# A change to a kernel

A Trainium2 kernel in raw Bass. Each change is traced through the code before it is run; then its result is given, and at the end why.

## The inputs

From the reference program:

~~~python
kernel_name = 'mk_seq_postln_d1_jaxref_r4_c45933'
_drawn_inputs = setup_inputs
def setup_inputs(seed: int=0):
    np.random.seed(seed)
    _w = jnp.asarray
    def _L0_attn_setup():
        import jax, jax.numpy as jnp
        import numpy as np
        K_FACTOR = 0.5
        key = jax.random.key(seed)
        k1, k2, k3, k4 = jax.random.split(key, 4)
        B, S, H, I = (1, 512, 1024, 2752)
        x = jax.random.normal(k1, (B, S, H), dtype=jnp.float32)
        w_gate = jax.random.normal(k2, (I, H), dtype=jnp.float32) * 0.02
        w_up = jax.random.normal(k3, (I, H), dtype=jnp.float32) * 0.02
        w_down = jax.random.normal(k4, (H, I), dtype=jnp.float32) * 0.02
        return {'x': x, 'w_gate': w_gate, 'w_up': w_up, 'w_down': w_down}
    _L0_attn_in = _L0_attn_setup()
    def _L0_ffn_setup():
        import jax, jax.numpy as jnp
        import numpy as np
        LORA_SCALING = 1.0 / 2.0
        def _qlora_linear(x, wq, A, B):
            w = jnp.tile(wq, (1, 4))
            base = x @ w.T
            lora = x @ A.T @ B.T
            return base + lora * LORA_SCALING
        key = jax.random.key(seed)
        ks = jax.random.split(key, 10)
        d, h, r = (1024, 2752, 2)
        return {'x': jax.random.normal(ks[0], (16, 1, d), dtype=jnp.float32), 'w1q': jax.random.normal(ks[1], (h, d // 4), dtype=jnp.float32) * 0.02, 'a1': jax.random.normal(ks[2], (r, d), dtype=jnp.float32) * 0.02, 'b1': jax.random.normal(ks[3], (h, r), dtype=jnp.float32) * 0.02, 'w3q': jax.random.normal(ks[4], (h, d // 4), dtype=jnp.float32) * 0.02, 'a3': jax.random.normal(ks[5], (r, d), dtype=jnp.float32) * 0.02, 'b3': jax.random.normal(ks[6], (h, r), dtype=jnp.float32) * 0.02, 'w2q': jax.random.normal(ks[7], (d, h // 4), dtype=jnp.float32) * 0.02, 'a2': jax.random.normal(ks[8], (r, h), dtype=jnp.float32) * 0.02, 'b2': jax.random.normal(ks[9], (d, r), dtype=jnp.float32) * 0.02}
    _L0_ffn_in = _L0_ffn_setup()
    _d = {'L0_attn_x': _L0_attn_in['x'], 'L0_attn_w_gate': _L0_attn_in['w_gate'], 'L0_attn_w_up': _L0_attn_in['w_up'], 'L0_attn_w_down': _L0_attn_in['w_down'], 'L0_ffn_w1q': _L0_ffn_in['w1q'], 'L0_ffn_a1': _L0_ffn_in['a1'], 'L0_ffn_b1': _L0_ffn_in['b1'], 'L0_ffn_w3q': _L0_ffn_in['w3q'], 'L0_ffn_a3': _L0_ffn_in['a3'], 'L0_ffn_b3': _L0_ffn_in['b3'], 'L0_ffn_w2q': _L0_ffn_in['w2q'], 'L0_ffn_a2': _L0_ffn_in['a2'], 'L0_ffn_b2': _L0_ffn_in['b2']}
    _x0 = _d['L0_attn_x']
    _d['L0_attn_x'] = jax.random.normal(jax.random.fold_in(jax.random.key(seed), 1), (2, 1024, 1024), dtype=_x0.dtype)
    del _x0
    return _d
def setup_inputs(seed=0):
    import zlib
    import numpy as np
    out = dict(_drawn_inputs(seed))
    spreads = {}
    factors = {'L0_ffn_a1': 8.0,
     'L0_ffn_b1': 8.0,
     'L0_ffn_a3': 8.0,
     'L0_ffn_b3': 8.0,
     'L0_ffn_a2': 8.0,
     'L0_ffn_b2': 8.0}
    for name, (base, spread) in spreads.items():
        noise = np.random.default_rng([zlib.crc32(name.encode()), seed]).standard_normal(out[name].shape)
        drawn = base * np.exp(spread * noise) if base else spread * noise
        out[name] = jnp.asarray(drawn.astype(out[name].dtype))
    for name, factor in factors.items():
        out[name] = (out[name] * factor).astype(out[name].dtype)
    return out
~~~

## The kernel

This version passes the check below. Parts that the changes do not touch are left out, as marked.

~~~python
from contextlib import ExitStack
import concourse.bass as bass
from concourse import mybir
F32 = mybir.dt.float32
F32R = mybir.dt.float32r
I8 = mybir.dt.int8
I16 = mybir.dt.int16
I32 = mybir.dt.int32
ALU = mybir.AluOpType
ACT = mybir.ActivationFunctionType
AX = mybir.AxisListType
RMAX = bass.bass_isa.ReduceOp.max
P = 128
TOK, H, I = 2048, 1024, 2752
TB = 512
NB = TOK // TB
NT = TB // P
KH = H // P
CW = 344
NJ = I // CW
KEEP_FROM = I // 2
NC = -(-I // P)
LASTC = I - (NC - 1) * P
# ... lines 24 to 32 stand in the diff
KQ = HQ // P
IQ = I // Q4
CQ = -(-IQ // P)
LASTQ = IQ - (CQ - 1) * P
R = 2
# ... lines 38 to 44 stand in the diff
    return P if c < CQ - 1 else LASTQ
class Steps:
    def __init__(self, eng, sem):
        self.eng, self.sem, self.base, self.n, self.outer = eng, sem, 0, 0, []
    def mark(self, ins):
        ins.then_inc(self.sem, 1)
        self.n += 1
        return self
    def done(self):
        self.eng.wait_ge(self.sem, self.base + self.n)
    def done_apart(self, passed):
        self.done()
        self.eng.sem_inc(passed, 1)
    def loop(self, i, per):
        self.outer.append((self.base, self.n))
        self.base, self.n = self.base + self.n + i * per, 0
    def end(self, per, count):
        assert self.n == per, (self.n, per)
        base, n = self.outer.pop()
        self.base, self.n = base, n + per * count
def program(nc, xT, xtok, wg, wu, wd, w13, w13t, w2, a13, a2, b1, b3, b2, out):
    x1 = nc.dram_tensor("x1", (NB, P, NT, H), F32, kind="Internal").ap()
    with ExitStack() as ctx:
        def sem(name):
            return ctx.enter_context(nc.semaphore(name))
# ... lines 70 to 74 left out
        at = {"next": start}
        def sb(name, shape, dt, size, offset=None):
            n = size
            for d in shape[1:]:
                n *= d
            o = at["next"] if offset is None else offset
            if offset is None:
                at["next"] = -(-(o + n) // 32) * 32
                assert at["next"] <= start + room, (name, at["next"] - start)
            at[name] = o
            return nc.alloc_sbuf_tensor_at(name, shape, dt, offset=o)
        v = sb("v", [P, NT, I], F32, 4)
        hTh = sb("hTh", [P, NC, TB], F32R, 4)
# ... lines 88 to 102 stand in the diff
        hc = sb("hc", [P, 2, NT], F32, 4)
        le = sb("le", [P, 2, NT], F32, 4)
        qa = sb("qa", [P, 2, NT], F32, 4)
        qb = sb("qb", [P, 2, NT], F32, 4)
# ... lines 107 to 113 stand in the diff
        bad = sb("bad", [P, 1], F32, 4)
        flag = sb("flag", [P, 1], F32, 4)
# ... lines 116 to 124 left out
        over = {"at": at["v"]}
# ... lines 126 to 132 left out
        w2h = put("w2h", [P, CQ, H], F32R)
        b13 = put("b13", [P, I], F32R)
        b2s = put("b2s", [P, H], F32R)
        a2s = put("a2s", [P, Q4, CQ, 2 * R], F32R)
        a2raw = put("a2raw", [P, Q4, CQ, R], F32)
        a13s = put("a13s", [P, KH, 2 * R], F32)
        keep = put("keep", [P, 2], F32)
        t2s = put("t2s", [P, TB], F32R)
# ... lines 141 to 151 stand in the diff
        xsl = put("xsl", [P, KQ, TB], F32R)
        lg = put("lg", [P, TB], F32R)
        lu = put("lu", [P, TB], F32R)
        th = put("th", [P, TB], F32R)
        tl = put("tl", [P, TB], F32R)
# ... lines 157 to 163 left out
        over["at"] = over_bt
        braw = put("braw", [P, I + H], F32)
        over["at"] = at["wh"]
        hqh = put("hqh", [P, CQ, TB], F32R)
# ... lines 168 to 174 stand in the diff
        t_done, t_hi, t_lo = sem("t_done"), sem("t_hi"), sem("t_lo")
        d_done, d_evac = sem("d_done"), sem("d_evac")
        probe, signs = sem("probe"), sem("signs")
        bad_ready, flag_ready = sem("bad_ready"), sem("flag_ready")
        x_in, ve_ready, rstd_ready, nb_ready, norm_done, x1_out = (
            sem("x_in"), sem("ve_ready"), sem("rstd_ready"), sem("nb_ready"), sem("norm_done"), sem("x1_out"))
        xa_in = [sem(f"xa_in{i}") for i in range(2)]
        small_in, b_zero, b_in, b_ready, a_ready, keep_ready = (
            sem("small_in"), sem("b_zero"), sem("b_in"), sem("b_ready"), sem("a_ready"), sem("keep_ready"))
        l_fold = sem("l_fold")
        x1t_done, x1t_ready, t1_done, l_ready = sem("x1t_done"), sem("x1t_ready"), sem("t1_done"), sem("l_ready")
        gg_done, uu_done, s_done, h_done, f_done = (
            sem("gg_done"), sem("uu_done"), sem("s_done"), sem("h_done"), sem("f_done"))
# ... lines 188 to 201 stand in the diff
            return base - 4 + min(i, 2) + 1 if i < 4 else base + i - 4 + 1
        def free_u(i, base, first):
            if first or i >= 4:
                return base + i - 4 + 1
# ... lines 206 to 250 stand in the diff
                for c0, n in ((0, CQ - 1), (CQ - 1, 1)):
                    rows = rows_of(c0)
                    sp.dma_start(a2raw[0:rows, q, c0:c0 + n, :],
                                 a2[q * IQ + c0 * P:q * IQ + c0 * P + n * rows, :].rearrange("(c p) r -> p c r", p=rows))\
                        .then_inc(small_in, 16)
            sp.wait_ge(b_zero, 1)
            for g in range(3):
                for i, (src, c0) in enumerate(((b1, 0), (b3, 0), (b2, I), (b2, I))):
                    r0 = 32 * g + R * (i % 2)
                    sp.dma_start(braw[r0:r0 + R, c0:c0 + src.shape[1]], src).then_inc(b_in, 16)
            def load_xa(b):
                sp.wait_ge(x1_out, 16 * NT * (b + 1))
# ... lines 263 to 285 stand in the diff
            load_xa(0)
            load_13(0, range(1, CQ))
            load_y(0)
            with sp.Fori(1, NB) as b:
# ... lines 290 to 293 left out
            sp.wait_ge(out_done, 16 * NT * NB)
        @block.gpsimd
        def _(pool):
# ... lines 297 to 299 left out
                                    pattern=[[-1, P]], channel_multiplier=1).then_inc(consts, 1)
            nc.gpsimd.iota(iota8[:], pattern=[[1, 8]], base=0, channel_multiplier=0,
# ... lines 302 to 323 stand in the diff
                for d in range(4):
                    one(base + ND - 4 + d, d, P if d < 2 else LASTC)
            def flagged(b):
                pool.wait_ge(bad_ready, b + 1)
                pool.sem_inc(passed_pool, 1)
                nc.gpsimd.partition_all_reduce(flag[:, 0:1], bad[:, 0:1], P, RMAX).then_inc(flag_ready, 1)
# ... lines 330 to 351 stand in the diff
            nc.gpsimd.affine_select(out=keep[:, 0:1], in_=keep[:, 0:1], compare_op=ALU.is_ge, fill=0.0, base=R - 1,
                                    pattern=[[0, 1]], channel_multiplier=-1).then_inc(keep_ready, 1)
            nc.gpsimd.affine_select(out=keep[:, 1:2], in_=keep[:, 1:2], compare_op=ALU.is_ge, fill=0.0, base=-R,
                                    pattern=[[0, 1]], channel_multiplier=1).then_inc(keep_ready, 1)
            pool.wait_ge(pe_used, USED2)
            nc.gpsimd.memset(braw[0:LR, :], 0.0).then_inc(b_zero, 1)
            for i, z in enumerate((lg, lu, t2s)):
# ... lines 359 to 365 stand in the diff
                    pool.wait_ge(hh_done, STEPS * b + m + 1)
                    nc.gpsimd.tensor_tensor(h2l[0:rows, m % 2, :], h2[0:rows, m % 2, :],
                                            h2h[0:rows, m % 2, :].bitcast(F32), ALU.subtract).then_inc(hl_done, 1)
                def low_q(c):
                    rows = rows_of(c)
                    pool.wait_ge(qh_done, CQ * b + c + 1)
                    nc.gpsimd.tensor_tensor(hql[0:rows, c, :], fold[0:rows, :], hqh[0:rows, c, :].bitcast(F32),
                                            ALU.subtract).then_inc(ql_done, 1)
# ... lines 374 to 390 left out
            steps_2(NB - 1, True)
            inv_std(2 * NB - 1)
# ... lines 393 to 443 stand in the diff
                        for h in range(2):
                            st.done()
# ... lines 446 to 465 stand in the diff
                    act.wait_ge(t_done, NC * b + c + 1)
                    if c == 0:
                        act.wait_ge(x1_out, 16 * NT * b)
                    nc.scalar.copy(hTh[0:rows, c, :], banks[c % 8][0:rows, :]).then_inc(t_hi, 1)
            def norm(b1, n, dst, sent):
                act.wait_ge(nb_ready, n + 1)
                for t in range(NT):
                    nc.scalar.activation(y[:, t, :], y[:, t, :], ACT.Identity, scale=rstd[:, t:t + 1],
                                         bias=nbias[:, t:t + 1]).then_inc(norm_done, 1)
                for t in range(NT):
# ... lines 476 to 525 stand in the diff
                    act.wait_ge(t1_done, NT * b + t)
                    act.wait_ge(l_fold, NT * b + t)
                for i in range(2):
                    nc.scalar.copy(x1T[:, 4 * i:4 * i + 4, :].rearrange("p k t -> p (k t)"), banks[5 + i][:, :])\
                        .then_inc(x1t_ready, 1)
            def steps_2(b, last):
                def high_h(m):
# ... lines 533 to 536 left out
                    nc.scalar.copy(h2h[0:rows, m % 2, :], h2[0:rows, m % 2, :]).then_inc(hh_done, 1)
                def high_q(c):
                    rows = rows_of(c)
                    act.wait_ge(f_done, CQ * b + c + 1)
                    nc.scalar.copy(hqh[0:rows, c, :], fold[0:rows, :]).then_inc(qh_done, 1)
# ... lines 542 to 563 left out
            nc.scalar.mul(b13[0:LR, :], braw[0:LR, 0:I], LORA).then_inc(b_ready, 1)
            nc.scalar.mul(b2s[0:LR, :], braw[0:LR, I:I + H], LORA).then_inc(b_ready, 1)
# ... lines 566 to 573 left out
        def _(dve):
# ... lines 575 to 578 left out
            dve.sem_inc(g_freed, 8)
            dve.sem_inc(u_freed, 8)
# ... lines 581 to 583 left out
            def take_gate(b):
                with dve.Fori(0, NJ // 2) as jj:
                    st.loop(jj, 16)
                    for q in range(2):
                        for t in range(NT):
                            dve.wait_ge(g_freed, 8 + 4 * NJ * b + 8 * jj + 4 * q + t + 1)
# ... lines 590 to 599 left out
            def count(b, r):
# ... lines 601 to 605 left out
                dve.wait_ge(signs, ROUNDS * b + r + 1)
# ... lines 607 to 612 left out
            def search(b):
# ... lines 614 to 620 left out
                for r in range(ROUNDS):
# ... lines 622 to 638 left out
                    step(V.tensor_tensor(qa[:, 0, :], qa[:, 0, :], qb[:, 1, :], ALU.mult))
# ... lines 640 to 648 stand in the diff
                        st.done_apart(passed_dve)
                        step(V.max(out=cand[:, 8 * c:8 * c + 8], in_=scr[:]))
                    st.done_apart(passed_dve)
                    step(V.max(out=top8[:], in_=cand[:]))
# ... lines 653 to 663 left out
                dve.sem_inc(passed_dve, 1)
# ... lines 665 to 667 left out
                with dve.Else():
                    dve.sem_inc(exact_s, EXACT)
# ... lines 670 to 760 left out
            def turned(b):
                for c in range(NC):
                    rows = P if c < NC - 1 else LASTC
                    dve.wait_ge(t_hi, NC * b + c + 1)
                    V.tensor_tensor(hTl[0:rows, c, :], banks[c % 8][0:rows, :], hTh[0:rows, c, :].bitcast(F32),
                                    ALU.subtract).then_inc(t_lo, 1)
# ... lines 767 to 775 left out
            with dve.Fori(1, NB) as b:
# ... lines 777 to 780 left out
                used = used_base(b, False)
# ... lines 782 to 820 left out
            def steps_2(b):
                for m in range(STEPS):
# ... lines 823 to 832 left out
                    if q == 1:
                        if c:
                            dve.wait_ge(ql_done, CQ * b + c)
                        step(V.tensor_tensor(fold[0:rows, :], h2[0:rows, 0, :], h2[0:rows, 1, :], ALU.add))
                    elif q > 1:
                        st.done()
                        ins = V.tensor_tensor(fold[0:rows, :], fold[0:rows, :], h2[0:rows, m % 2, :], ALU.add)
                        if q == 3:
                            ins.then_inc(f_done, 1)
                            dve.wait_ge(f_done, CQ * b + c + 1)
# ... lines 843 to 864 left out
            V.scalar_tensor_tensor(out=b13[64:LR, :], in0=braw[64:LR, 0:I], scalar=LORA,
                                   in1=b13[64:LR, :].bitcast(F32), op0=ALU.mult, op1=ALU.subtract).then_inc(b_ready, 1)
            V.scalar_tensor_tensor(out=b2s[64:LR, :], in0=braw[64:LR, I:I + H], scalar=LORA,
                                   in1=b2s[64:LR, :].bitcast(F32), op0=ALU.mult, op1=ALU.subtract).then_inc(b_ready, 1)
# ... lines 869 to 888 left out
        def _(pe):
            pe.wait_ge(consts, 2)
            def three(dst, ah, al, bh, bl, start, stop):
# ... lines 892 to 902 stand in the diff
                                    if k == 0:
                                        pe.wait_ge(freed, 4 * NJ * b + 8 * jj + 4 * q + t + 1)
                                    tt = slice(t * P, (t + 1) * P)
                                    ins = three(banks[4 * q + t][:, 0:CW], xTh[:, k, tt], xTl[:, k, tt], wh[:, w],
                                                wl[:, w], k == 0, k == KH - 1)
                                    if k == KH - 1 and t < NT - 1:
                                        ins.then_inc(done, 1)
                            ins.then_inc(pe_used, 1)
            def down(b1, base):
                for c in range(NC):
                    rows = P if c < NC - 1 else LASTC
                    for n in range(2):
                        d = 2 * c + n
                        pe.wait_ge(lo_done, base + d + 1)
                        w = slice((d % 4) * 512, (d % 4 + 1) * 512)
                        for t in range(NT):
                            tt = slice(t * P, (t + 1) * P)
                            ins = three(banks[2 * t + n][:, :], hTh[0:rows, c, tt], hTl[0:rows, c, tt],
                                        wh[0:rows, w], wl[0:rows, w], c == 0, c == NC - 1)
                            if c == NC - 1 and t < NT - 1:
                                ins.then_inc(d_done, 1)
                        ins.then_inc(pe_used, 1)
            def turn(b):
                pe.wait_ge(u_freed, 8 + 4 * NJ * (b + 1))
                for c in range(NC):
                    rows = P if c < NC - 1 else LASTC
                    if c >= 8:
                        pe.wait_ge(t_lo, NC * b + c - 8 + 1)
                        pe.sem_inc(passed_pe, 1)
                    for t in range(NT):
# ... lines 933 to 956 stand in the diff
                    pe.wait_ge(x1t_ready, 2 * (NT * b + t))
                for k in range(KH):
# ... lines 959 to 961 left out
            def low_rank(b, t):
                pe.wait_ge(x1t_ready, 2 * (NT * b + t + 1))
                if t == 0:
                    pe.sem_inc(passed_pe, 1)
                for k in range(KH):
                    ins = nc.tensor.matmul(banks[7][0:2 * R, t * P:(t + 1) * P], a13s[:, k, :], x1T[:, k, :],
# ... lines 968 to 974 stand in the diff
                    rows = rows_of(c)
                    pe.wait_ge(hl_done, STEPS * b + m + 1)
                    pe.sem_inc(passed_pe, 1)
                    w = a2s[0:rows, q, c, :]
                    i1 = nc.tensor.matmul(banks[4][0:2 * R, :], w, h2h[0:rows, m % 2, :], start=m == 0, stop=False)
                    if frees:
                        i1.then_inc(pe_used, 4)
                    nc.tensor.matmul(banks[4][0:2 * R, :], w, h2l[0:rows, m % 2, :], start=False,
                                     stop=m == STEPS - 1).then_inc(t2_done, 1)
                for m in range(STEPS):
                    c, q = m // Q4, m % Q4
                    rows = rows_of(c)
                    if q == 0:
                        pe.wait_ge(lo_done, base + 4 * c + 4)
                        pe.sem_inc(passed_pe, 1)
                    for i, (low_x, done) in enumerate(((lg, gg_done), (lu, uu_done))):
                        dst = banks[2 * (m % 2) + i][0:rows, :]
                        if m >= 2:
                            pe.wait_ge((s_done, h_done)[i], STEPS * b + m - 1)
                            pe.sem_inc(passed_pe, 1)
# ... lines 995 to 998 left out
                        nc.tensor.matmul(dst, b13[0:LR, mm], low_x[0:LR, :], start=False, stop=True).then_inc(done, 1)
# ... lines 1000 to 1003 left out
            def down_2(b, t):
                if t == 0:
                    pe.wait_ge(ql_done, CQ * (b + 1))
                    pe.sem_inc(passed_pe, 1)
                elif t >= 2:
                    pe.wait_ge(e_evac, 2 * NT * b + 2 * (t - 1))
                    pe.sem_inc(passed_pe, 1)
                tt = slice(t * P, (t + 1) * P)
                for n in range(2):
                    dst, w = banks[2 * (t % 2) + n][:, :], slice(n * 512, (n + 1) * 512)
# ... lines 1014 to 1017 left out
                    if t == 0 and n == 0:
                        pe.wait_ge(t2_ready, b + 1)
                        pe.sem_inc(passed_pe, 1)
                    nc.tensor.matmul(dst, t2s[0:LR, tt], b2s[0:LR, w], start=False, stop=True).then_inc(e_done, 1)
# ... lines 1022 to 1024 left out
                turn_x(0, t)
                low_rank(0, t)
# ... lines 1027 to 1033 stand in the diff
                    turn_x(b + 1, t)
                    down_2(b, t)
# ... lines 1036 to 1039 left out
def kernel(L0_attn_x, L0_attn_w_gate, L0_attn_w_up, L0_attn_w_down, L0_ffn_w1q, L0_ffn_a1, L0_ffn_b1, L0_ffn_w3q,
# ... lines 1041 to 1045 left out
    xT = np.ascontiguousarray(x.reshape(NB, TB, KH, P).transpose(0, 3, 2, 1)).reshape(NB, P, KH * TB)
# ... lines 1047 to 1052 left out
    w13 = np.ascontiguousarray(full.transpose(2, 0, 4, 5, 1, 3)).reshape(CQ - 1, 2, KQ, P, Q4 * P)
    w13t = np.ascontiguousarray(w[:, :, (CQ - 1) * P:].transpose(0, 3, 4, 1, 2)).reshape(2, KQ, P, Q4 * LASTQ)
    a13 = np.concatenate([np.asarray(L0_ffn_a1), np.asarray(L0_ffn_a3)]).reshape(2 * R, KH, P)
    def turned(a):
        return np.ascontiguousarray(np.asarray(a).T)
# ... lines 1058 to 1067 left out
~~~

## The check

Each version is built for the chip and then run in the instruction-level simulator with its race detector on. The run must end, and the outputs must be finite and agree with the reference within bounds. A version can fail by a data race, a semaphore race, a deadlock, NaN or inf, wrong values, a read of memory that it has not written, or a refusal by the build. The simulator fills memory that was never written with NaN and refuses most reads of bytes that still belong to an earlier tile.

## Change 1, to the kernel above

~~~diff
--- before.py
+++ after.py
@@ -24,9 +24,7 @@
 ROUNDS = 6
 BIG = 1.0e30
 EPS = 1e-5
-NX, NG, ND, NU = KH, NJ * KH // 2, 2 * NC, NJ * KH // 2
-RAW0 = NX + NG + NU
-RAWB = NX + NG + ND + NU
+NG, ND, NU = NJ * KH // 2, 2 * NC, NJ * KH // 2
 USED0, USEDB = NG + NU, NG + ND + NU
 Q4 = 4
 HQ = H // Q4
@@ -38,7 +36,6 @@
 LORA = 0.5
 STEPS = CQ * Q4
 LR = 96
-RAW2 = RAW0 + RAWB * (NB - 1) + ND
 NW2, NW13 = 2 * CQ, 4 * CQ
 USED2 = USED0 + USEDB * (NB - 1) + ND
 def rows_of(c):
@@ -88,15 +85,16 @@
         hTl = sb("hTl", [P, NC, TB], F32R, 4)
         xTh = sb("xTh", [P, KH, TB], F32R, 4)
         xTl = sb("xTl", [P, KH, TB], F32R, 4)
-        raw = sb("raw", [P, 2, 2 * CW], F32, 4)
         wh = sb("wh", [P, 8 * CW], F32R, 4)
         wl = sb("wl", [P, 8 * CW], F32R, 4)
+        x_in_place = sb("x_in_place", [P, KH, TB], F32, 4, offset=at["xTl"])
+        w_in_place = sb("w_in_place", [P, 8 * CW], F32, 4, offset=at["wl"])
         sgn = sb("sgn", [P, NT, I], I8, 1)
         junkd = sb("junkd", [P, I], I8, 1)
         junka = sb("junka", [P, I // 2], I8, 1)
         ident = sb("ident", [P, P], F32, 4)
         y = sb("y", [P, NT, H], F32, 4, offset=at["hTh"])
-        scr = sb("scr", [P, I // 4], F32, 4, offset=at["junkd"])
+        scr = sb("scr", [P, I // 2], F32, 4)
         mags = sb("mags", [P, NT, NJ], F32, 4)
         tc = sb("tc", [P, 2, NT], F32, 4)
         lc = sb("lc", [P, 2, NT], F32, 4)
@@ -107,7 +105,7 @@
         negt = sb("negt", [P, NT], F32, 4)
         ssum = sb("ssum", [P, 2, 2], F32, 4)
         sadd = sb("sadd", [P, 2], F32, 4)
-        cand = sb("cand", [P, 32], F32, 4)
+        cand = sb("cand", [P, 16], F32, 4)
         top8 = sb("top8", [P, 8], F32, 4)
         pick = sb("pick", [P, 8], F32, 4)
         iota8 = sb("iota8", [P, 8], F32, 4)
@@ -141,11 +139,13 @@
         assert over["at"] <= at["hTh"]
         over["at"] = at["xTh"]
         w2l = put("w2l", [P, CQ, H], F32R)
+        w2_in_place = sb("w2_in_place", [P, CQ, H], F32, 4, offset=at["w2l"])
         xa = put("xa", [P, 2, H], F32)
-        assert over["at"] <= at["raw"]
+        assert over["at"] <= at["wh"]
         over["at"] = at["hTh"] + NT * H * 4
         w13h = put("w13h", [P, 8, 512], F32R)
         w13l = put("w13l", [P, 8, 512], F32R)
+        w13_in_place = sb("w13_in_place", [P, 8, 512], F32, 4, offset=at["w13l"])
         x1T = put("x1T", [P, KH, P], F32)
         xf = put("xf", [P, KQ, P], F32)
         xsh = put("xsh", [P, KQ, TB], F32R)
@@ -168,7 +168,11 @@
         hql = put("hql", [P, CQ, TB], F32R)
         assert over["at"] <= at["junkd"]
         banks = [bank(f"bank{i}") for i in range(8)]
-        raw_in = [sem(f"raw_in{i}") for i in range(2)]
+        raw_in = [sem(f"raw_in{i}") for i in range(4)]
+        x_raw = [sem(f"x_raw{i}") for i in range(KH)]
+        x_hi, x_lo = sem("x_hi"), sem("x_lo")
+        w2_raw = [sem(f"w2_raw{i}") for i in range(NW2)]
+        w2_hi, w2_lo = sem("w2_hi"), sem("w2_lo")
         hi_done, lo_done, pe_used = sem("hi_done"), sem("lo_done"), sem("pe_used")
         g_done, g_freed = sem("g_done"), sem("g_freed")
         u_done, u_freed = sem("u_done"), sem("u_freed")
@@ -188,14 +192,15 @@
         hh_done, hl_done, t2_done, t2_ready = sem("hh_done"), sem("hl_done"), sem("t2_done"), sem("t2_ready")
         qh_done, ql_done, e_done, e_evac, y_in, out_done = (
             sem("qh_done"), sem("ql_done"), sem("e_done"), sem("e_evac"), sem("y_in"), sem("out_done"))
-        passed_dve, passed_pool, passed_pe = sem("passed_dve"), sem("passed_pool"), sem("passed_pe")
+        passed_dve, passed_pool, passed_pe, passed_sp = (
+            sem("passed_dve"), sem("passed_pool"), sem("passed_pe"), sem("passed_sp"))
         exact_s = sem("exact_s")
         consts, dve_s, act_s, pool_s = sem("consts"), sem("dve_s"), sem("act_s"), sem("pool_s")
         block = ctx.enter_context(nc.Block())
-        def raw_base(b, first):
-            return 0 if first else RAW0 + RAWB * (b - 1)
         def used_base(b, first):
             return 0 if first else USED0 + USEDB * (b - 1)
+        def landed(base, i):
+            return 4 * base + 16 * (i // 4) + 16
         def free_g(i, b, first):
             return (used_base(b, first) + i - 4 + 1) if (i >= 4 or not first) else None
         def free_d(i, base):
@@ -206,45 +211,69 @@
             return base - 4 + min(i + 1, 3) + 1
         @block.sync
         def _(sp):
-            def load(n, slot, src, width):
-                if n is not None:
-                    sp.wait_ge(lo_done, n - 1)
-                sp.dma_start(raw[0:src.shape[0], slot, 0:width], src).then_inc(raw_in[slot], 16)
-            def load_x(b, base, first):
-                for k in range(NX):
-                    load(None if first and k < 2 else base + k, k % 2, xT[bass.ds(b, 1), :, k * TB:(k + 1) * TB]
-                         .rearrange("o p n -> (o p) n"), TB)
+            def load(slot, dst, src, free):
+                if free is not None:
+                    sp.wait_ge(pe_used, free)
+                sp.sem_inc(passed_sp, 1)
+                sp.dma_start(dst, src).then_inc(raw_in[slot], 16)
+            def load_gu_piece(w, chunk, i, free):
+                c, s = i % 4 * 2 * CW, slice(i % 4 * 2 * CW, (i % 4 + 1) * 2 * CW)
+                load(i % 4, w_in_place[:, s],
+                     w[bass.ds(chunk, 1), :, c:c + 2 * CW].rearrange("o p n -> (o p) n"), free)
+            def load_head(b, base, first):
+                for i in range(4):
+                    for k in (2 * i, 2 * i + 1):
+                        if not first:
+                            sp.wait_ge(pe_used, base - 4 + i + 1)
+                        sp.sem_inc(passed_sp, 1)
+                        sp.dma_start(x_in_place[:, k, :], xT[bass.ds(b, 1), :, k * TB:(k + 1) * TB]
+                                     .rearrange("o p n -> (o p) n")).then_inc(x_raw[k], 16)
+                    load_gu_piece(wg, 0, i, None if first else base - 4 + i + 1)
             def load_gu(w, base):
-                with sp.Fori(0, NJ // 2) as jj:
-                    for i in range(8):
-                        c = (i % 4) * 2 * CW
-                        load(base + 8 * jj + i, i % 2,
-                             w[bass.ds(2 * jj + i // 4, 1), :, c:c + 2 * CW].rearrange("o p n -> (o p) n"), 2 * CW)
-            def load_d(base):
-                with sp.Fori(0, NC - 1) as c:
-                    for n in range(2):
-                        load(base + 2 * c + n, n, wd[bass.ds(c * P, P), n * 512:(n + 1) * 512], 512)
-                for n in range(2):
-                    load(base + 2 * (NC - 1) + n, n, wd[(NC - 1) * P:I, n * 512:(n + 1) * 512], 512)
+                with sp.Fori(0, NJ // 2 - 1) as jj:
+                    for i in range(4, 12):
+                        load_gu_piece(w, 2 * jj + i // 4, i, base + 8 * jj + i - 3)
+                for i in range(NG - 4, NG):
+                    load_gu_piece(w, NJ - 1, i, base + i - 3)
+            def load_u(base, first):
+                for i in range(4):
+                    load_gu_piece(wu, 0, i, free_u(i, base, first))
+                load_gu(wu, base)
+            def load_d(base, between=None):
+                def piece(c, d, free, rows=P):
+                    s = slice(d % 4 * 512, (d % 4 + 1) * 512)
+                    load(d % 4, w_in_place[0:rows, s], wd[bass.ds(c * P, rows), d % 2 * 512:(d % 2 + 1) * 512], free)
+                for d in range(4):
+                    piece(d // 2, d, free_d(d, base))
+                if between is not None:
+                    between()
+                with sp.Fori(1, ND // 4 - 1) as g:
+                    for d in range(4):
+                        piece(2 * g + d // 2, d, base + 4 * g + d - 3)
+                for d in range(ND - 4, ND):
+                    piece(d // 2, d, base + d - 3, P if d < ND - 2 else LASTC)
             def x_tiles(b1, used):
                 sp.wait_ge(pe_used, used)
+                sp.sem_inc(passed_sp, 1)
                 sp.dma_start(y[:, :, :], xtok[bass.ds(b1, 1), :, :, :].rearrange("o p t h -> (o p) t h"))\
                     .then_inc(x_in, 16)
-            load_x(0, 0, True)
-            load_gu(wg, NX)
-            load_gu(wu, NX + NG)
+            load_head(0, 0, True)
+            load_gu(wg, 0)
+            load_u(NG, True)
             with sp.Fori(1, NB) as b:
-                base = raw_base(b, False)
-                load_x(b, base, False)
-                load_gu(wg, base + NX)
-                load_d(base + NX + NG)
-                x_tiles(b - 1, used_base(b, False) + NG + 16)
-                load_gu(wu, base + NX + NG + ND)
-            load_d(raw_base(NB, False))
+                base = used_base(b, False)
+                load_head(b, base, False)
+                load_gu(wg, base)
+                load_d(base + NG)
+                x_tiles(b - 1, base + NG + 16)
+                load_u(base + NG + ND, False)
+            def load_w2():
+                for d in range(NW2):
+                    rows = rows_of(d // 2)
+                    sp.dma_start(w2_in_place[0:rows, d // 2, (d % 2) * 512:(d % 2 + 1) * 512],
+                                 w2[d // 2 * P:d // 2 * P + rows, (d % 2) * 512:(d % 2 + 1) * 512]).then_inc(w2_raw[d], 16)
+            load_d(used_base(NB, False), load_w2)
             x_tiles(NB - 1, used_base(NB, False) + 16)
-            for d in range(NW2):
-                rows = rows_of(d // 2)
-                load(RAW2 + d, d % 2, w2[d // 2 * P:d // 2 * P + rows, (d % 2) * 512:(d % 2 + 1) * 512], 512)
             sp.wait_ge(t_done, NC * NB)
             sp.dma_start(a13s[:, :, :], a13).then_inc(small_in, 16)
             for q in range(Q4):
@@ -263,23 +292,33 @@
                 for t in range(NT):
                     if t >= 2 or not (isinstance(b, int) and b == 0):
                         sp.wait_ge(x1t_done, NT * b + t - 1)
+                    sp.sem_inc(passed_sp, 1)
                     sp.dma_start(xa[:, t % 2, :], x1[bass.ds(b, 1), :, t, :].rearrange("o p h -> (o p) h"))\
                         .then_inc(xa_in[t % 2], 16)
             def load_13(b, chunks):
-                base = RAW2 + NW2 + NW13 * b
+                base = USED2 + NW13 * b
                 for c in chunks:
+                    first = isinstance(b, int) and b == 0
                     for i in range(4):
                         w, k = i // 2, i % 2
-                        if c < CQ - 1:
-                            load(base + 4 * c + i, i % 2, w13[c, w, k], 512)
+                        s, m = (c % 2) * 4 + i, Q4 * rows_of(c)
+                        if first and c < 2:
+                            sp.wait_ge(pe_used, USED2)
                         else:
-                            load(base + 4 * c + i, i % 2, w13t[w, k], Q4 * LASTQ)
+                            sp.wait_ge(pe_used, base + 4 * (c - 1))
+                        if not (first and c == 0):
+                            sp.sem_inc(passed_sp, 1)
+                            sp.wait_ge(hi_done, base + 4 * (c - 1) + i + 1)
+                        sp.sem_inc(passed_sp, 1)
+                        sp.dma_start(w13_in_place[:, s, 0:m], w13[c, w, k] if c < CQ - 1 else w13t[w, k])\
+                            .then_inc(raw_in[i], 16)
             def load_y(b):
                 sp.wait_ge(x1_out, 16 * NT * NB)
                 if isinstance(b, int) and b == 0:
                     pass
                 else:
                     sp.wait_ge(out_done, 16 * NT * b)
+                sp.sem_inc(passed_sp, 1)
                 sp.dma_start(y[:, :, :], x1[bass.ds(b, 1), :, :, :].rearrange("o p t h -> (o p) t h"))\
                     .then_inc(y_in, 16)
             load_13(0, (0,))
@@ -302,22 +341,30 @@
                            allow_small_or_imprecise_dtypes=True).then_inc(consts, 1)
             nc.gpsimd.memset(mhalf[:], -0.5).then_inc(pool_s, 1)
             pool.wait_ge(pool_s, 2)
-            def low(n, slot, hi, lo, width, rows=P):
+            def less(hi, lo, landed, done):
+                nc.gpsimd.tensor_tensor(lo, landed, hi.bitcast(F32), ALU.subtract).then_inc(done, 1)
+            def low(n, hi, lo, landed):
                 pool.wait_ge(hi_done, n + 1)
-                nc.gpsimd.tensor_tensor(lo, raw[0:rows, slot, 0:width], hi.bitcast(F32), ALU.subtract)\
-                    .then_inc(lo_done, 1)
-            def low_x(base):
-                for k in range(NX):
-                    low(base + k, k % 2, xTh[:, k, :], xTl[:, k, :], TB)
-            def low_gu(base):
-                with pool.Fori(0, NJ // 2) as jj:
+                less(hi, lo, landed, lo_done)
+            def low_gu_piece(n, i):
+                s = slice((i % 4) * 2 * CW, (i % 4 + 1) * 2 * CW)
+                low(n, wh[:, s], wl[:, s], w_in_place[:, s])
+            def low_head(b, base):
+                for i in range(4):
+                    for k in (2 * i, 2 * i + 1):
+                        pool.wait_ge(x_hi, KH * b + k + 1)
+                        less(xTh[:, k, :], xTl[:, k, :], x_in_place[:, k, :], x_lo)
+                    low_gu_piece(base + i, i)
+            def low_gu(base, given=0):
+                for i in range(given, 8):
+                    low_gu_piece(base + i, i)
+                with pool.Fori(1, NJ // 2) as jj:
                     for i in range(8):
-                        s = slice((i % 4) * 2 * CW, (i % 4 + 1) * 2 * CW)
-                        low(base + 8 * jj + i, i % 2, wh[:, s], wl[:, s], 2 * CW)
+                        low_gu_piece(base + 8 * jj + i, i)
             def low_d(base):
                 def one(n, d, rows):
                     s = slice((d % 4) * 512, (d % 4 + 1) * 512)
-                    low(n, d % 2, wh[0:rows, s], wl[0:rows, s], 512, rows)
+                    low(n, wh[0:rows, s], wl[0:rows, s], w_in_place[0:rows, s])
                 with pool.Fori(0, NC // 2 - 1) as c:
                     for d in range(4):
                         one(base + 4 * c + d, d, P)
@@ -330,22 +377,27 @@
             def inv_std(b1):
                 pool.wait_ge(ve_ready, b1 + 1)
                 nc.gpsimd.tensor_tensor(rstd[:], ve[:], mhalf[:], ALU.pow).then_inc(rstd_ready, 1)
-            low_x(0)
-            low_gu(NX)
+            low_head(0, 0)
+            low_gu(0, 4)
+            for i in range(8):
+                low_gu_piece(NG + i, i)
             flagged(0)
-            low_gu(NX + NG)
+            with pool.Fori(1, NJ // 2) as jj:
+                for i in range(8):
+                    low_gu_piece(NG + 8 * jj + i, i)
             with pool.Fori(1, NB) as b:
-                base = raw_base(b, False)
-                low_x(base)
-                low_gu(base + NX)
-                low_d(base + NX + NG)
+                base = used_base(b, False)
+                low_head(b, base)
+                low_gu(base, 4)
+                low_d(base + NG)
                 flagged(b)
                 inv_std(b - 1)
-                low_gu(base + NX + NG + ND)
-            low_d(raw_base(NB, False))
+                low_gu(base + NG + ND)
+            low_d(used_base(NB, False))
             for d in range(NW2):
                 c, s, rows = d // 2, slice((d % 2) * 512, (d % 2 + 1) * 512), rows_of(d // 2)
-                low(RAW2 + d, d % 2, w2h[0:rows, c, s], w2l[0:rows, c, s], 512, rows)
+                pool.wait_ge(w2_hi, d + 1)
+                less(w2h[0:rows, c, s], w2l[0:rows, c, s], w2_in_place[0:rows, c, s], w2_lo)
             inv_std(NB - 1)
             nc.gpsimd.memset(keep[:], 1.0).then_inc(pool_s, 1)
             pool.wait_ge(pool_s, 3)
@@ -359,7 +411,7 @@
                 nc.gpsimd.memset(z[0:LR, :].bitcast(F32), 0.0).then_inc(keep_ready, 1)
             def low_13(b, c, i):
                 s, m = (c % 2) * 4 + i, Q4 * rows_of(c)
-                low(RAW2 + NW2 + NW13 * b + 4 * c + i, i % 2, w13h[:, s, 0:m], w13l[:, s, 0:m], m)
+                low(USED2 + NW13 * b + 4 * c + i, w13h[:, s, 0:m], w13l[:, s, 0:m], w13_in_place[:, s, 0:m])
             def steps_2(b, last):
                 def low_h(m):
                     rows = rows_of(m // Q4)
@@ -393,51 +445,43 @@
         @block.scalar
         def _(act):
             st = Steps(act, act_s)
-            def high(n, slot, hi, width, free, rows=P):
-                act.wait_ge(raw_in[slot], n[0])
-                if free is not None:
-                    act.wait_ge(pe_used, free)
-                nc.scalar.copy(hi, raw[0:rows, slot, 0:width]).then_inc(hi_done, 1)
-            def landed(base, i):
-                return [base * 8 + 16 * (i // 2) + 16]
-            def high_x(base, b, first):
-                for k in range(NX):
-                    free = None if first else used_base(b, False) - 4 + k // 2 + 1
-                    high(landed(base, k), k % 2, xTh[:, k, :], TB, free)
-            def high_gu(base, jbase, i, free):
+            def high(count, slot, hi, piece):
+                act.wait_ge(raw_in[slot], count)
+                nc.scalar.copy(hi, piece).then_inc(hi_done, 1)
+            def high_gu_piece(count, i):
                 s = slice((i % 4) * 2 * CW, (i % 4 + 1) * 2 * CW)
-                high(landed(base, i + jbase * 0), i % 2, wh[:, s], 2 * CW, free)
-            def high_d(base, d, used, rows=P):
+                high(count, i % 4, wh[:, s], w_in_place[:, s])
+            def high_d(base, d):
+                rows = P if d < ND - 2 else LASTC
                 s = slice((d % 4) * 512, (d % 4 + 1) * 512)
-                high(landed(base, d), d % 2, wh[0:(P if d < ND - 2 else LASTC), s], 512, free_d(d, used),
-                     P if d < ND - 2 else LASTC)
-            def evac(b, j, p, ubase):
+                high(landed(base, d), d % 4, wh[0:rows, s], w_in_place[0:rows, s])
+            def head(b, base):
+                for i in range(4):
+                    for k in (2 * i, 2 * i + 1):
+                        act.wait_ge(x_raw[k], 16 * b + 16)
+                        nc.scalar.copy(xTh[:, k, :], x_in_place[:, k, :]).then_inc(x_hi, 1)
+                    high_gu_piece(landed(base, i), i)
+            def evac(b, j, p, base):
                 for t in range(NT):
                     if t < NT - 1:
                         act.wait_ge(g_done, 3 * NJ * b + 3 * j + t + 1)
                     else:
-                        act.wait_ge(pe_used, ubase + 4 * j + 4)
+                        act.wait_ge(pe_used, base + 4 * j + 4)
                     nc.scalar.activation(v[:, t, bass.ds(j * CW, CW)], banks[4 * p + t][:, 0:CW], ACT.Silu)\
                         .then_inc(g_freed, 1)
-            def gate(b, base, ubase, first):
-                for i in range(4):
-                    high(landed(base, i), i % 2, wh[:, i * 2 * CW:(i + 1) * 2 * CW], 2 * CW,
-                         None if first else ubase - 4 + i + 1)
+            def gate(b, base, first):
                 if not first:
                     act.wait_ge(t_done, NC * b)
                 def ahead(jj, q):
-                    for i in range(4):
-                        n = 4 * (q + 1) + i
-                        high([base * 8 + 64 * jj + 16 * (n // 2) + 16], i % 2,
-                             wh[:, i * 2 * CW:(i + 1) * 2 * CW], 2 * CW, ubase + 8 * jj + n - 4 + 1)
+                    for i in range(4 * q + 4, 4 * q + 8):
+                        high_gu_piece(landed(base + 8 * jj, i), i)
                 with act.Fori(0, NJ // 2 - 1) as jj:
                     for q in range(2):
                         ahead(jj, q)
-                        evac(b, 2 * jj + q, q, ubase)
+                        evac(b, 2 * jj + q, q, base)
                 ahead(NJ // 2 - 1, 0)
-                evac(b, NJ - 2, 0, ubase)
-                return lambda: evac(b, NJ - 1, 1, ubase)
-            def search(b, pieces):
+                evac(b, NJ - 2, 0, base)
+            def search(b, piece):
                 for r in range(ROUNDS):
                     act.wait_ge(probe, ROUNDS * b + r + 1)
                     for t in (2, 3):
@@ -446,20 +490,17 @@
                             ins = nc.scalar.activation(junka[:, :], v[:, t, h * (I // 2):(h + 1) * (I // 2)], ACT.Sign,
                                                        bias=negt[:, t:t + 1], accum_out=ssum[:, t - 2, h:h + 1])
                             st.mark(ins)
+                            if t == 2 or h == 0:
+                                piece()
                     st.done()
                     act.sem_inc(signs, 1)
-                    pieces(r)
-            def up(base, ubase, first, lead):
-                for i in range(4):
-                    if i >= lead:
-                        high(landed(base, i), i % 2, wh[:, i * 2 * CW:(i + 1) * 2 * CW], 2 * CW,
-                             free_u(i, ubase, first))
-                for i in range(4, 8):
-                    high(landed(base, i), i % 2, wh[:, (i - 4) * 2 * CW:(i - 3) * 2 * CW], 2 * CW, ubase + i - 3)
+                    piece()
+            def up(base, given):
+                for i in range(given, 8):
+                    high_gu_piece(landed(base, i), i)
                 with act.Fori(1, NJ // 2) as jj:
                     for i in range(8):
-                        high([base * 8 + 64 * jj + 16 * (i // 2) + 16], i % 2,
-                             wh[:, (i % 4) * 2 * CW:(i % 4 + 1) * 2 * CW], 2 * CW, ubase + 8 * jj + i - 3)
+                        high_gu_piece(landed(base + 8 * jj, i), i)
             def turned(b):
                 for c in range(NC):
                     rows = P if c < NC - 1 else LASTC
@@ -476,50 +517,47 @@
                     act.wait_ge(norm_done, NT * n + t + 1)
                     act.dma_start(dst[bass.ds(b1, 1), :, t, :].rearrange("o p h -> (o p) h"), y[:, t, :])\
                         .then_inc(sent, 16)
-            high_x(0, 0, True)
-            tail = gate(0, NX, 0, True)
-            tail()
-            search(0, lambda r: None)
-            up(NX + NG, NG, True, 0)
+            head(0, 0)
+            gate(0, 0, True)
+            for i in range(4):
+                high_gu_piece(landed(NG, i), i)
+            evac(0, NJ - 1, 1, 0)
+            ahead_u = list(range(4, 8))
+            search(0, lambda: ahead_u and high_gu_piece(landed(NG, ahead_u[0]), ahead_u.pop(0)))
+            up(NG, 8)
+            def block_1(b, last):
+                base = used_base(b, False)
+                gate(b, base, False)
+                for d in range(4):
+                    high_d(base + NG, d)
+                evac(b, NJ - 1, 1, base)
+                ahead_d = list(range(4, ND))
+                search(b, lambda: high_d(base + NG, ahead_d.pop(0)))
+                for d in ahead_d:
+                    high_d(base + NG, d)
+                up(base + NG + ND, 0)
+                norm(b - 1, b - 1, x1, x1_out)
+                if not last:
+                    head(b + 1, base + USEDB)
+                turned(b)
+            head(1, USED0)
             turned(0)
-            with act.Fori(1, NB) as b:
-                base, used = raw_base(b, False), used_base(b, False)
+            with act.Fori(1, NB - 1) as b:
                 st.loop(b - 1, 4 * ROUNDS)
-                high_x(base, b, False)
-                tail = gate(b, base + NX, used, False)
-                dbase = base + NX + NG
-                for d in range(4):
-                    high_d(dbase, d, used + NG)
-                tail()
-                given = [4]
-                def pieces(r):
-                    for _ in range(5):
-                        high_d(dbase, given[0], used + NG)
-                        given[0] += 1
-                search(b, pieces)
-                while given[0] < ND:
-                    high_d(dbase, given[0], used + NG)
-                    given[0] += 1
-                up(base + NX + NG + ND, used + NG + ND, False, 0)
-                norm(b - 1, b - 1, x1, x1_out)
-                turned(b)
-                st.end(4 * ROUNDS, NB - 1)
+                block_1(b, False)
+                st.end(4 * ROUNDS, NB - 2)
+            block_1(NB - 1, True)
             for d in range(ND):
-                high_d(raw_base(NB, False), d, used_base(NB, False))
+                high_d(used_base(NB, False), d)
+            act.wait_ge(t_done, NC * NB)
             for d in range(NW2):
                 c, s, rows = d // 2, slice((d % 2) * 512, (d % 2 + 1) * 512), rows_of(d // 2)
-                if d == 0:
-                    act.wait_ge(t_done, NC * NB)
-                high([RAW2 * 8 + 16 * (d // 2) + 16], d % 2, w2h[0:rows, c, s], 512, None, rows)
+                act.wait_ge(w2_raw[d], 16)
+                nc.scalar.copy(w2h[0:rows, c, s], w2_in_place[0:rows, c, s]).then_inc(w2_hi, 1)
             norm(NB - 1, NB - 1, x1, x1_out)
             def high_13(b, c, i):
                 s, m = (c % 2) * 4 + i, Q4 * rows_of(c)
-                n = NW2 + NW13 * b + 4 * c + i
-                if isinstance(b, int) and b == 0 and c < 2:
-                    free = USED2
-                else:
-                    free = USED2 + NW13 * b + 4 * (c - 1)
-                high([RAW2 * 8 + (NW2 + NW13 * b + 4 * c) * 8 + 16 * (i // 2) + 16], i % 2, w13h[:, s, 0:m], m, free)
+                high(4 * (USED2 + NW13 * b) + 16 * (c + 1), i, w13h[:, s, 0:m], w13_in_place[:, s, 0:m])
             def turned_x(b, t):
                 act.wait_ge(x1t_done, NT * b + t + 1)
                 if not (isinstance(b, int) and b == 0 and t == 0):
@@ -640,9 +678,9 @@
                     st.done()
                     step(V.tensor_tensor(tc[:, 0, :], qa[:, 0, :], lc[:, 0, :], ALU.add))
                 step(V.tensor_scalar(qa[:, 0, :], hc[:, 1, :], -(KEEP_FROM + 1.0), None, ALU.add))
-                Q = I // 4
+                Q = I // 2
                 for t in range(NT):
-                    for c in range(4):
+                    for c in range(2):
                         st.done()
                         step(V.scalar_tensor_tensor(out=scr[:], in0=v[:, t, c * Q:(c + 1) * Q], scalar=hc[:, 0, t:t + 1],
                                                     in1=v[:, t, c * Q:(c + 1) * Q], op0=ALU.is_lt, op1=ALU.mult))
@@ -892,11 +930,18 @@
                 nc.tensor.matmul(dst, ah, bh, start=start, stop=False)
                 nc.tensor.matmul(dst, ah, bl, start=False, stop=False)
                 return nc.tensor.matmul(dst, al, bh, start=False, stop=stop)
-            def gate_up(b, base, xwait, done, freed):
-                with pe.Fori(0, NJ // 2) as jj:
-                    for q in range(2):
+            def gate_up(b, base, done, freed, takes_x=False):
+                chunks(b, base, 0, (0,), done, freed, takes_x)
+                chunks(b, base, 0, (1,), done, freed)
+                with pe.Fori(1, NJ // 2) as jj:
+                    chunks(b, base, jj, (0, 1), done, freed)
+            def chunks(b, base, jj, qs, done, freed, takes_x=False):
+                if True:
+                    for q in qs:
                         for i in range(4):
                             pe.wait_ge(lo_done, base + 8 * jj + 4 * q + i + 1)
+                            if takes_x:
+                                pe.wait_ge(x_lo, KH * b + 2 * i + 2)
                             for k in (2 * i, 2 * i + 1):
                                 w = slice(k * CW, (k + 1) * CW)
                                 for t in range(NT):
@@ -933,24 +978,24 @@
                         ins = nc.tensor.transpose(banks[c % 8][0:rows, t * P:(t + 1) * P],
                                                   v[:, t, c * P:c * P + rows], ident[:, :])
                     ins.then_inc(t_done, 1)
-            gate_up(0, NX, None, g_done, g_freed)
+            gate_up(0, 0, g_done, g_freed, True)
             pe.wait_ge(g_freed, 8 + 4 * NJ)
-            gate_up(0, NX + NG, None, u_done, u_freed)
+            gate_up(0, NG, u_done, u_freed)
             turn(0)
             with pe.Fori(1, NB) as b:
-                base = raw_base(b, False)
+                base = used_base(b, False)
                 pe.wait_ge(t_lo, NC * b)
                 pe.sem_inc(passed_pe, 1)
-                gate_up(b, base + NX, None, g_done, g_freed)
+                gate_up(b, base, g_done, g_freed, True)
                 pe.wait_ge(g_freed, 8 + 4 * NJ * (b + 1))
                 pe.sem_inc(passed_pe, 1)
-                down(b - 1, base + NX + NG)
+                down(b - 1, base + NG)
                 pe.wait_ge(d_evac, 8 * b)
                 pe.sem_inc(passed_pe, 1)
-                gate_up(b, base + NX + NG + ND, None, u_done, u_freed)
+                gate_up(b, base + NG + ND, u_done, u_freed)
                 turn(b)
             pe.wait_ge(t_lo, NC * NB)
-            down(NB - 1, raw_base(NB, False))
+            down(NB - 1, used_base(NB, False))
             def turn_x(b, t):
                 pe.wait_ge(xa_in[t % 2], 16 * (2 * b + t // 2 + 1))
                 if not (isinstance(b, int) and b == 0 and t == 0):
@@ -968,7 +1013,7 @@
                                            start=k == 0, stop=k == KH - 1)
                 ins.then_inc(t1_done, 1)
             def steps_2(b):
-                base = RAW2 + NW2 + NW13 * b
+                base = USED2 + NW13 * b
                 pe.wait_ge(l_ready, b + 1)
                 def low_h(m, frees):
                     c, q = m // Q4, m % Q4
@@ -1027,7 +1072,7 @@
             pe.wait_ge(b_ready, 4)
             pe.wait_ge(a_ready, 2 * Q4)
             pe.wait_ge(keep_ready, 5)
-            pe.wait_ge(lo_done, RAW2 + NW2)
+            pe.wait_ge(w2_lo, NW2)
             with pe.Fori(0, NB - 1) as b:
                 steps_2(b)
                 for t in range(NT):
~~~

### Trace

1. Hunks in order.
 - Constants: `NX`, `RAW0`, `RAWB` and `RAW2` go; `USED0`/`USEDB` count pieces.
 - Buffers: `raw` goes. Views `x_in_place` (on `xTl`), `w_in_place` (on `wl`), `w2_in_place` (on `w2l`) and `w13_in_place` (on `w13l`) come. `scr` gets its own space, twice as wide; `cand` halves to 16.
 - Semaphores: `raw_in` grows to 4; `x_raw` (8), `x_hi`, `x_lo`, `w2_raw` (12), `w2_hi`, `w2_lo`, `passed_sp` are new.
 - SP: DMAs land directly in the low-part buffers after `pe_used`; w2 loads move inside the last `load_d`.
 - Pool: `low` subtracts in place; `flagged(0)` moves after eight up pieces.
 - ACT: copies interleave with the search; `head(b + 1)` runs ahead of `turned(b)`; the last block is peeled.
 - DVE: two halves instead of four quarters.
 - PE: waits on `x_lo`; bases become `used_base`.

2. Space. `raw` was 2*688*4 = 5504 bytes per partition. `scr` now takes 1376*4 = 5504. `cand` shrinks by 64 bytes. The sum does not grow. The new semaphores number about 27; the total stays far from the 256 that the Trainium skill gives.

3. Piece counts. KH = 8 and NJ = 8, so NG = NU = 32; NC = 22, so ND = 44; USED0 = 64, USEDB = 108. PE increments `pe_used` once per piece i, 4 per chunk, 32 per `gate_up`. `landed(base, i)` = 4*base + 16*(i//4) + 16. For base 0 and i = 0, 5, 31 it gives 16, 32, 128. Each slot receives 16 per four pieces, so 31 is the eighth load of slot 3: 128. All bases are multiples of 4. w2 is not on `raw_in`, and `high_13` uses 4*(USED2 + NW13*b) + 16*(c+1), consistent with that.

4. Can a gate or up load overwrite `wl` in use? Piece n loads after `pe_used` >= n - 3, so piece 4 waits for 1: the first use of slot 0 is finished. PE finished only after `lo_done`, which followed the ACT copy. For the switch from 688-wide to 512-wide pieces, `free_d` gives base - 3, base - 2, base - 1, base - 1 for d = 0..3. d = 3 spans columns 1536 to 2048, inside old piece 2 (1376 to 2064), so base - 1 is exactly enough for `wh` and `wl`. The way back, `free_u`, gives base - 2, base - 1, base, base; up piece 0 (0 to 688) covers d slots 0 and 1. Closed.

5. Can `load_head` overwrite x still in use? Slices k = 2i, 2i+1 wait for `pe_used` >= base - 4 + i + 1, the last up piece that reads those k. ACT copies after `x_raw[k]` reaches 16*b + 16, Pool subtracts after `x_hi`, PE waits `x_lo` KH*b + 2*i + 2 in the first gate chunk. Each k has its own semaphore, which matches the warning of the Trainium skill on DMA about two flights sharing one. Closed.

6. Does the search deadlock? `search` calls `piece()` for (t=2,h=0), (t=2,h=1), (t=3,h=0) and once after `signs`: 4 per round, 24 in all. Block 0 has four pieces and then does nothing; later blocks hold 40, leaving 16 for the loop after. Up piece 4 needs `pe_used` NG + 1. PE reaches it once `g_freed` is complete, and ACT's tail evacuation precedes the search. Pool takes the eight up pieces before `flagged(0)`. No cycle appears in the printed lines.

7. DVE halves. `scr[:]` is 1376 wide, Q = 1376, `c*Q` covers 0 and 1376, `cand` columns 0..15 are all written before `V.max(out=top8...)`. The top eight of two per-half top eights is the top eight of the whole. `scr` no longer aliases `junkd`. Closed.

8. Now w2. `put("w2l", [P, CQ, H])` starts at `at["xTh"]`. CQ = 6, so it takes 24576 bytes; `xTh` takes 8*512*4 = 16384, then `xTl` follows. Load d writes `w2_in_place[0:rows, d // 2, (d % 2)*512 ...]`, which is bytes 2048*d to 2048*d + 2047. Loads 0..7 therefore cover `xTh[:, 0..7, :]` one for one, and loads 8..11 cover `xTl[:, 0..3, :]`.

9. Which reader of `xTh` is last? The up `gate_up` of block NB - 1 = 3. Its chunk 7 issues pieces i = 0..3, reading `xTh[:, k, tt]` and `xTl[:, k, tt]` with k = 2i, 2i+1. With base = used_base(4) = 64 + 108*3 = 388, these pieces raise `pe_used` to 385, 386, 387, 388. The last one, k = 6 and 7, finishes at 388.

10. What does SP wait for before w2? `load_d(used_base(NB, False), load_w2)` issues four down pieces waiting 385, 386, 387, 387, then calls `between()`. `load_w2` holds no wait at all, only `sp.dma_start(...).then_inc(w2_raw[d], 16)`. The strongest wait behind the w2 loads is thus `pe_used` >= 387. Loads 0..5 land on k = 0..5, and loads 8..11 on `xTl` k = 0..3; pieces 0..2 are complete for those. Loads 6 and 7 land on `xTh[:, 6, :]` and `xTh[:, 7, :]`, which piece 3 reads until 388.

11. Does anything else order loads 6 and 7 after piece 3? Earlier SP waits are smaller: the last up load waits base - 4 = 384, and `x_tiles(NB - 2, ...)` a lower count still. `passed_sp` is only incremented here and is not an SP wait. The next wait of 388 or more, base + 4 - 3 = 389 in the group loop, comes after `between()`. ACT's `act.wait_ge(t_done, NC * NB)` guards the copy into `w2h`, not the DMA. Placement on SP's queue behind earlier DMAs gives no order with TensorE; the Trainium skill on the architecture says engines run in parallel and meet only through semaphores. Piece 3 is 2*4*3 = 24 matmuls of 344 columns, issued just as 387 is reached. So the DMA writes and matmul reads of the same bytes have no ordering.

12. Could that be wrong values rather than a race? Several DMAs are issued ahead of load 6, so its bytes may land after piece 3 and the numbers may stay right, but the accesses remain unordered and the detector is on. The other paths closed: gate, up, down, x and search. The forecast is a data race on `xTh` slices 6 and 7 between the w2 loads and the last up piece.

Verdict before the run: it fails with a data race (chance of passing: 6 in 100).

### Result

The version failed with a semaphore race.

~~~text
SemaphoreRace: SP (I-567) increments semaphore 103:raw_in3 from 384 to 400 and is not ordered after Activation (I-2577)'s wait for it >= 384, which can be met by SP (I-549) (incremented it to 384) and also by this update: on hardware the wait may pass after either.
~~~

## Trying a fix

The count 384 on `raw_in3` is its 24th load, piece 95, the last gate piece of block 1: `USED0` + `NG` = 96 pieces have been issued. SP I-567 makes it 400 with down piece 99, d = 3. `free_d(3, 96)` gives 96 - 4 + min(3, 2) + 1 = 95, so SP waits only for piece 94. That frees the bytes, as trace step 4 found, but orders nothing after Activation's wait for piece 95. Direct landing moved this wait to SP without adapting it to four slot semaphores. Each load must follow the previous piece's use in its slot, base + d - 3. The last `load_d` slips likewise, with 387 instead of 388, also leaving the w2 race of step 10. Mending `free_d` cures both; `free_u` is already strong enough.

~~~diff
--- before.py
+++ after.py
@@ -205,5 +205,5 @@
             return (used_base(b, first) + i - 4 + 1) if (i >= 4 or not first) else None
         def free_d(i, base):
-            return base - 4 + min(i, 2) + 1 if i < 4 else base + i - 4 + 1
+            return base + i - 4 + 1
         def free_u(i, base, first):
             if first or i >= 4:
~~~

Piece 3 of each down pass now waits for `pe_used` >= base, which follows `lo_done`, `hi_done` and Activation's wait. The later w2 DMAs then follow the last reader of `xTh`. Activation takes d = 3 before evacuating gate chunk 7, but PE can finish that chunk after chunk 5 was evacuated, so no cycle arises. Counts and space stay unchanged. The remaining risk is a fault in left-out lines or in the many other moved waits. Chance of passing: 77 in 100.

The patched version passed the check.

The pass confirms that base + d - 3 removes the reported race and brings no deadlock; the patched version was not run on a chip. It cures the fault. It gives up the overlap of load d = 3 with the last matmuls of the piece before the down pass. The try's "must follow the previous piece's use" is too strong for the semaphore: a wait on `hi_done` for that piece would order it too. The w2 ordering was not tested alone.

## Why change 1 failed

Where DMA loads each add 16 to one semaphore, an increment that a wait did not count must be ordered after that wait, or after the increments that the wait counted; this rests on how a wait for at least a count works. Before the change, `sp.wait_ge(lo_done, n - 1)` held each load behind the previous copy from its slot, and the `min` bound guarded ACT's copy into `wh`, not the load. A chip could give wrong values (not run): the Trainium skill on DMA says that increments of a later transfer can fill the count, so ACT could copy a piece before it has landed.

The trace in hindsight. Step 4 went wrong. It closed `free_d` with "base - 1 is exactly enough for `wh` and `wl`", comparing columns 1536 to 2048 with piece 2. That holds for bytes. It left open whether the same wait separates two loads that raise one `raw_in` semaphore; step 3 only checked totals. Step 5 cited the shared-semaphore warning, but for `x_raw` alone. Setting each wait of `load(d % 4, ...)` beside ACT's wait for the previous piece in that slot would have shown the overlap.

Steps 8 to 11 describe a second ordering gap that the printed code supports, in the last `load_d`. The message does not report it, and no run shows it. The patched version lacks it, since d = 3 there waits for 388 before `between()`. Step 12 ranked it first, and wrongly listed down among the closed paths, because step 4 had closed the earlier place.

To carry over. When several DMA loads raise one semaphore that a consumer waits on by count, check each load's wait twice: against the earlier accesses to the bytes it overwrites, and against the consumer's pending wait for the previous load on that same semaphore. For the second, it is also enough that the load is ordered after the increments which that pending wait counts.
